# Moving the output-projection weight ternarisation from the last attention group into the first, and respacing the vector engine's work in the last group

A Trainium2 kernel in raw Bass, reviewed for correctness before it was run.

## The reference

~~~python
import numpy as np
import jax
import jax.numpy as jnp
def _softmax(x, axis=-1):
    return jax.nn.softmax(x, axis=axis)
def _gelu(x):
    return jax.nn.gelu(x, approximate=True)
def _silu(x):
    return jax.nn.silu(x)
def _sigmoid(x):
    return jax.nn.sigmoid(x)
def _layernorm(x, axis=-1, eps=1e-05):
    m = jnp.mean(x, axis=axis, keepdims=True)
    v = jnp.var(x, axis=axis, keepdims=True)
    return (x - m) / jnp.sqrt(v + eps)
def _scatter_add(tgt, idx, src, axis=0):
    return tgt.at[idx].add(src)
def _segment_sum(src, seg, n):
    return jax.ops.segment_sum(src, seg, n)
kernel_name = 'mk_seq_preln_d1_jaxref_r8_a8cc95'
def setup_inputs(seed: int=0):
    np.random.seed(seed)
    _w = jnp.asarray
    def _L0_attn_setup():
        import jax, jax.numpy as jnp
        import numpy as np
        DIM = 256
        NUM_HEADS = 16
        NUM_KV_HEADS = 4
        HEAD_DIM = DIM // NUM_HEADS
        Q_SIZE = NUM_HEADS * HEAD_DIM
        KV_SIZE = NUM_KV_HEADS * HEAD_DIM
        GROUP_SIZE = 128
        ROPE_BASE = 10000.0
        RMS_EPS = 1.1920929e-07
        def ternary_linear(x, w, group_size=GROUP_SIZE):
            wb = w.astype(jnp.bfloat16)
            wg = wb.reshape(-1, group_size)
            scale = jnp.clip(jnp.mean(jnp.abs(wg), axis=-1, keepdims=True), 1e-08, None)
            q = jnp.clip(jnp.round(wg / scale), -1.0, 1.0)
            w_ternary = wb + jax.lax.stop_gradient((q * scale).reshape(wb.shape) - wb)
            return x @ w_ternary.astype(x.dtype).T
        def rms_norm(x):
            return x * jax.lax.rsqrt(jnp.mean(x * x, axis=-1, keepdims=True) + RMS_EPS)
        def rope_cos_sin(seq_len, head_dim, base, dtype):
            inv_freq = 1.0 / base ** (jnp.arange(0, head_dim, 2, dtype=jnp.float32) / head_dim)
            t = jnp.arange(seq_len, dtype=jnp.float32)
            freqs = jnp.outer(t, inv_freq)
            return (jnp.cos(freqs)[None, :, None, :].astype(dtype), jnp.sin(freqs)[None, :, None, :].astype(dtype))
        def apply_rotary_emb(x, cos, sin):
            half = x.shape[-1] // 2
            x1, x2 = (x[..., :half], x[..., half:])
            return jnp.concatenate((x1 * cos + x2 * sin, x1 * -sin + x2 * cos), axis=-1)
        key = jax.random.key(seed)
        k1, k2, k3 = jax.random.split(key, 3)
        x = jax.random.normal(k1, (2, 256, DIM), dtype=jnp.float32)
        w_qkv = jax.random.normal(k2, (Q_SIZE + 2 * KV_SIZE, DIM), dtype=jnp.float32) * 0.02
        w_proj = jax.random.normal(k3, (DIM, DIM), dtype=jnp.float32) * 0.02
        q_gain = jnp.full((NUM_HEADS,), 1.0, dtype=jnp.float32)
        return {'x': x, 'w_qkv': w_qkv, 'w_proj': w_proj, 'q_gain': q_gain}
    _L0_attn_in = _L0_attn_setup()
    def _L0_ffn_setup():
        import jax, jax.numpy as jnp
        import numpy as np
        B, S, D = (4, 256, 256)
        E, F = (8, 176)
        FS = 352
        TOP_K = 2
        INIT = 0.02
        key = jax.random.key(seed)
        ks = jax.random.split(key, 8)
        return {'x': jax.random.normal(ks[0], (B, S, D), dtype=jnp.float32), 'w_router': jax.random.normal(ks[1], (D, E), dtype=jnp.float32) * INIT, 'w1': jax.random.normal(ks[2], (E, D, F), dtype=jnp.float32) * INIT, 'w2': jax.random.normal(ks[3], (E, F, D), dtype=jnp.float32) * INIT, 'w3': jax.random.normal(ks[4], (E, D, F), dtype=jnp.float32) * INIT, 'ws1': jax.random.normal(ks[5], (D, FS), dtype=jnp.float32) * INIT, 'ws2': jax.random.normal(ks[6], (FS, D), dtype=jnp.float32) * INIT, 'ws3': jax.random.normal(ks[7], (D, FS), dtype=jnp.float32) * INIT}
    _L0_ffn_in = _L0_ffn_setup()
    _d = {'L0_attn_x': _L0_attn_in['x'], 'L0_attn_w_qkv': _L0_attn_in['w_qkv'], 'L0_attn_w_proj': _L0_attn_in['w_proj'], 'L0_attn_q_gain': _L0_attn_in['q_gain'], 'L0_ffn_w_router': _L0_ffn_in['w_router'], 'L0_ffn_w1': _L0_ffn_in['w1'], 'L0_ffn_w2': _L0_ffn_in['w2'], 'L0_ffn_w3': _L0_ffn_in['w3'], 'L0_ffn_ws1': _L0_ffn_in['ws1'], 'L0_ffn_ws2': _L0_ffn_in['ws2'], 'L0_ffn_ws3': _L0_ffn_in['ws3']}
    _x0 = _d['L0_attn_x']
    _d['L0_attn_x'] = jax.random.normal(jax.random.fold_in(jax.random.key(seed), 1), (1, 2048, 256), dtype=_x0.dtype)
    del _x0
    return _d
def reference(L0_attn_x, L0_attn_w_qkv, L0_attn_w_proj, L0_attn_q_gain, L0_ffn_w_router, L0_ffn_w1, L0_ffn_w2, L0_ffn_w3, L0_ffn_ws1, L0_ffn_ws2, L0_ffn_ws3):
    def _L0_attn_ref(x, w_qkv, w_proj, q_gain):
        import jax, jax.numpy as jnp
        import numpy as np
        DIM = 256
        NUM_HEADS = 16
        NUM_KV_HEADS = 4
        HEAD_DIM = DIM // NUM_HEADS
        Q_SIZE = NUM_HEADS * HEAD_DIM
        KV_SIZE = NUM_KV_HEADS * HEAD_DIM
        GROUP_SIZE = 128
        ROPE_BASE = 10000.0
        RMS_EPS = 1.1920929e-07
        def ternary_linear(x, w, group_size=GROUP_SIZE):
            wb = w.astype(jnp.bfloat16)
            wg = wb.reshape(-1, group_size)
            scale = jnp.clip(jnp.mean(jnp.abs(wg), axis=-1, keepdims=True), 1e-08, None)
            q = jnp.clip(jnp.round(wg / scale), -1.0, 1.0)
            w_ternary = wb + jax.lax.stop_gradient((q * scale).reshape(wb.shape) - wb)
            return x @ w_ternary.astype(x.dtype).T
        def rms_norm(x):
            return x * jax.lax.rsqrt(jnp.mean(x * x, axis=-1, keepdims=True) + RMS_EPS)
        def rope_cos_sin(seq_len, head_dim, base, dtype):
            inv_freq = 1.0 / base ** (jnp.arange(0, head_dim, 2, dtype=jnp.float32) / head_dim)
            t = jnp.arange(seq_len, dtype=jnp.float32)
            freqs = jnp.outer(t, inv_freq)
            return (jnp.cos(freqs)[None, :, None, :].astype(dtype), jnp.sin(freqs)[None, :, None, :].astype(dtype))
        def apply_rotary_emb(x, cos, sin):
            half = x.shape[-1] // 2
            x1, x2 = (x[..., :half], x[..., half:])
            return jnp.concatenate((x1 * cos + x2 * sin, x1 * -sin + x2 * cos), axis=-1)
        bsz, seqlen, dim = x.shape
        qkv = ternary_linear(x, w_qkv)
        q = qkv[..., :Q_SIZE].reshape(bsz, seqlen, NUM_HEADS, HEAD_DIM)
        k = qkv[..., Q_SIZE:Q_SIZE + KV_SIZE].reshape(bsz, seqlen, NUM_KV_HEADS, HEAD_DIM)
        v = qkv[..., Q_SIZE + KV_SIZE:].reshape(bsz, seqlen, NUM_KV_HEADS, HEAD_DIM)
        q, k = (rms_norm(q), rms_norm(k))
        cos, sin = rope_cos_sin(seqlen, HEAD_DIM, ROPE_BASE, q.dtype)
        q = apply_rotary_emb(q, cos, sin)
        k = apply_rotary_emb(k, cos, sin)
        q = q * q_gain.astype(q.dtype)[None, None, :, None]
        groups = NUM_HEADS // NUM_KV_HEADS
        qg = q.reshape(bsz, seqlen, NUM_KV_HEADS, groups, HEAD_DIM)
        scale = 1.0 / jnp.sqrt(jnp.asarray(HEAD_DIM, q.dtype))
        scores = jnp.einsum('bqhgd,bkhd->bhgqk', qg, k) * scale
        causal = jnp.tril(jnp.ones((seqlen, seqlen), dtype=bool))
        scores = jnp.where(causal, scores, jnp.asarray(-jnp.inf, scores.dtype))
        attn = jax.nn.softmax(scores, axis=-1)
        y = jnp.einsum('bhgqk,bkhd->bqhgd', attn, v).reshape(bsz, seqlen, dim)
        return ternary_linear(rms_norm(y), w_proj)
    def _L0_ffn_ref(x, w_router, w1, w2, w3, ws1, ws2, ws3):
        import jax, jax.numpy as jnp
        import numpy as np
        B, S, D = (4, 256, 256)
        E, F = (8, 176)
        FS = 352
        TOP_K = 2
        INIT = 0.02
        b, s, h = x.shape
        xf = x.reshape(-1, h)
        T = xf.shape[0]
        n_experts = w1.shape[0]
        scores = jax.nn.sigmoid(xf @ w_router)
        top_vals, top_idx = jax.lax.top_k(scores, TOP_K)
        top_vals = top_vals / jnp.sum(top_vals, axis=-1, keepdims=True)
        combine = jnp.zeros((T, n_experts), dtype=x.dtype)
        combine = combine.at[jnp.arange(T)[:, None], top_idx].add(top_vals)
        out = jnp.zeros_like(xf)
        for e in range(n_experts):
            he = jax.nn.silu(xf @ w1[e]) * (xf @ w3[e])
            out = out + combine[:, e:e + 1] * (he @ w2[e])
        shared = jax.nn.silu(xf @ ws1) * (xf @ ws3) @ ws2
        return (out + shared).reshape(b, s, h)
    x = L0_attn_x
    x = x + _L0_attn_ref(_layernorm(x, axis=-1), L0_attn_w_qkv, L0_attn_w_proj, L0_attn_q_gain)
    x = x + _L0_ffn_ref(_layernorm(x, axis=-1), L0_ffn_w_router, L0_ffn_w1, L0_ffn_w2, L0_ffn_w3, L0_ffn_ws1, L0_ffn_ws2, L0_ffn_ws3)
    return x
_drawn_inputs = setup_inputs
def setup_inputs(seed=0):
    import zlib
    import numpy as np
    out = dict(_drawn_inputs(seed))
    spreads = {'L0_attn_q_gain': (1.0, 0.2)}
    factors = {'L0_ffn_w_router': 6.733,
     'L0_ffn_w1': 5.934,
     'L0_ffn_w2': 5.832,
     'L0_ffn_w3': 5.827,
     'L0_ffn_ws1': 2.944,
     'L0_ffn_ws2': 2.907,
     'L0_ffn_ws3': 2.899}
    for name, (base, spread) in spreads.items():
        noise = np.random.default_rng([zlib.crc32(name.encode()), seed]).standard_normal(out[name].shape)
        drawn = base * np.exp(spread * noise) if base else spread * noise
        out[name] = jnp.asarray(drawn.astype(out[name].dtype))
    for name, factor in factors.items():
        out[name] = (out[name] * factor).astype(out[name].dtype)
    return out
~~~

## The kernel before

This version passed the check below.

Parts that the change does not touch are left out, as marked.

~~~python
from contextlib import ExitStack
import numpy as np
import concourse.bass as bass
from concourse import mybir
ALU = mybir.AluOpType
ACT = mybir.ActivationFunctionType
AX = mybir.AxisListType.X
F32 = mybir.dt.float32
F32R = mybir.dt.float32r
BF16 = mybir.dt.bfloat16
I32 = mybir.dt.int32
P = 128
T = 2048
D = 256
KD = D // P
NT = T // P
CH = 512
TPC = CH // P
NC = T // CH
NH, NKV, HD = 16, 4, 16
HPG = NH // NKV
QKV = (NH + 2 * NKV) * HD
HS = HPG + 1
QPROD = (0, 0, 0, 1, 1, 2)
KPROD = (0, 1, 2, 0, 1, 0)
KW = len(QPROD) * HD + 2
VW = 32
GROUP = 128
E, F, FS = 8, 176, 352
FI = P // E
ME = F // FI
M_TILES = ME + -(-FS // P)
FALL = E * F + FS
RMS_EPS = 1.1920929e-07
LN_EPS = 1e-05
SCALE = HD ** -0.5
NPB = 4
NSB = 3
LAG = 2
UNITS = [(j, kt) for j in range(NC) for kt in range(TPC * (j + 1))]
NU = len(UNITS)
LAST_OF = [max(u for u, (c, _) in enumerate(UNITS) if c == j) for j in range(NC)]
RPC = 3
ROUNDS = RPC * NC
PIECES = [("up", 0, k, part) for k in range(KD) for part in range(3)]
PIECES += [("down", m0, m1) for m0, m1 in ((0, 4), (4, 8), (8, ME), (ME, M_TILES))]
PIECES += [("up", 1, k, part) for k in range(KD) for part in range(3)]
PIECE_COLS = 4 * D
NEXT_ROUNDS = {26 + r: [("round", 1, r)] for r in range(ROUNDS - 2)}
NEXT_ROUNDS[NU - 1] = [("round", 1, r) for r in (ROUNDS - 2, ROUNDS - 1)]
FIRST_GROUP = {
    1: [("round", 0, r) for r in range(RPC, 2 * RPC)], 4: [("out", 0, 0)],
    8: [("round", 0, 6), ("round", 0, 7)], 9: [("round", 0, 8)], 12: [("out", 0, 1)],
    15: [("round", 0, 9)], 16: [("round", 0, 10)], 17: [("round", 0, 11)], 24: [("out", 0, 2)],
    **{30 + r: [("round", 1, r)] for r in range(ROUNDS - 3)},
    NU - 1: [("round", 1, r) for r in range(ROUNDS - 3, ROUNDS)],
}
MID_GROUP = {1: [("out", 1, 3)], 4: [("out", 0, 0)], 12: [("out", 0, 1)], 24: [("out", 0, 2)], **NEXT_ROUNDS}
LAST_GROUP = {
    1: [("out", 1, 3)], 4: [("out", 0, 0)], 9: [("weights",)], 12: [("out", 0, 1)],
    16: [("step", 0)], 18: [("step", 1)], 20: [("step", 2)], 21: [("step", 3)], 24: [("out", 0, 2)],
    28: [("step", 4)], 30: [("step", 5)], 32: [("step", 6)], 34: [("step", 7)], 36: [("step", 8)],
    NU - 1: [("out", 0, 3)],
}
STEPS = 9
STEP_AT = {1: 0, 3: 1, 4: 2, 5: 3, 8: 4, 10: 5, 11: 6, 13: 7, 14: 8}
def uses(schedule):
    return sum(len(v) for v in schedule.values())
X_FIRST = RPC
X_MID = X_FIRST + uses(FIRST_GROUP)
X_LAST = X_MID + (NKV - 2) * uses(MID_GROUP)
X_FFN = X_LAST + uses(LAST_GROUP)
def tile_rows(m):
    return P if m < M_TILES - 1 else FALL - (M_TILES - 1) * P
def first_col(u):
    j, kt = UNITS[u]
    return max(0, kt - TPC * j) * P
def on_diagonal(u):
    j, kt = UNITS[u]
    return kt >= TPC * j
def build(nc, x, w_qkv, w_proj, q_gain, w_router, w1, w2, w3, ws1, ws2, ws3, rope_cos, rope_sin, out):
    x_t = x.rearrange("a (t p) d -> (a p) t d", p=P)
    out_t = out.rearrange("a (t p) d -> (a p) t d", p=P)
    with ExitStack() as ctx:
        def sb(name, shape, dt, where=ctx):
            return where.enter_context(nc.sbuf_tensor(name, shape, dt))
        def sem(name):
            return ctx.enter_context(nc.semaphore(name))
# ... lines 89 to 96 left out
        shift_parts = sb("shift_parts", [P, 2, NH], BF16)
        wqT = sb("wqT", [P, KD, QKV], F32R)
        wpT = sb("wpT", [P, KD, D], F32R)
        wr_f = sb("wr_f", [P, KD, E], F32)
# ... lines 101 to 103 left out
        mv = sb("mv", [P, NT, 2], F32)
        sm = sb("sm", [P, 5, NT * HS], F32)
        x_aff = sb("x_aff", [P, 2, NT], F32)
        y_sb = sb("y_sb", [P, NT, D], F32)
# ... lines 108 to 128 left out
        hid_lo = sb("hid_lo", [P, 2, CH], F32R, ffn)
        o_f = sb("o_f", [P, TPC, D], F32, ffn)
        ffn.close()
        sb("hold_attention", [P, (2 * HPG * T + 2 * T) // 2 + NPB * HPG * CH], F32)
        prep = ExitStack()
        qkv = sb("qkv", [P, NT, QKV], F32, prep)
        stack = sb("stack", [P, NT, HS, KW], BF16, prep)
        wk_a = sb("wk_a", [P, NT, HS, HD], F32, prep)
        wk_b = sb("wk_b", [P, NT, HS, HD], F32, prep)
        wk_c = sb("wk_c", [P, NT, HS, HD], F32, prep)
        part1 = sb("part1", [P, NT, HS, HD], BF16, prep)
        part2 = sb("part2", [P, NT, HS, HD], BF16, prep)
        x_sb = sb("x_sb", [P, NT, D], F32, prep)
        xT_hi = sb("xT_hi", [P, 2, KD, CH], F32R, prep)
        xT_lo = sb("xT_lo", [P, 2, KD, CH], F32R, prep)
        tern = sb("tern", [P, 2, 3, D], BF16, prep)
        wload = sb("wload", [P, 2, 3, D], F32, prep)
        prep.close()
        w1_hi = sb("w1_hi", [P, KD, FALL], F32R)
        w1_lo = sb("w1_lo", [P, KD, FALL], F32R)
        w3_hi = sb("w3_hi", [P, KD, FALL], F32R)
        w3_lo = sb("w3_lo", [P, KD, FALL], F32R)
        w2_hi = sb("w2_hi", [P, M_TILES, D], F32R)
        w2_lo = sb("w2_lo", [P, M_TILES, D], F32R)
        stage = sb("stage", [P, 2, PIECE_COLS], F32)
        xc_hi = sb("xc_hi", [P, KD, CH], F32R)
        xc_lo = sb("xc_lo", [P, KD, CH], F32R)
        sc = sb("sc", [P, 6, TPC, E], F32)
        comb_b = sb("comb_b", [P, CH], F32)
        ps = ctx.enter_context(nc.psum_tensor("ps", [P, 8, CH], F32))
        O_BANK, X_BANK = 6, 7
        xb = ps[:, X_BANK, :].bitcast(BF16)
        ld_w = [sem("ld_w_qkv"), sem("ld_w_proj")]
        ld_x = [sem(f"ld_x{c}") for c in range(NC)]
        ld_small = sem("ld_small")
# ... lines 164 to 169 left out
        vseq = sem("vseq")
        wb_ready = sem("wb_ready")
        sign_ready = sem("sign_ready")
        tern_ready = sem("tern_ready")
        ternT = sem("ternT")
# ... lines 175 to 201 left out
        h1_ready = sem("h1_ready")
        h3_ready = sem("h3_ready")
        silc_ready = sem("silc_ready")
        sil_ready = sem("sil_ready")
        hid_ready = sem("hid_ready")
        hid_hi_ready = sem("hid_hi_ready")
        hid_lo_ready = sem("hid_lo_ready")
        down_done = sem("down_done")
        of_ready = sem("of_ready")
        def filled(j, m):
            return M_TILES * j + m + 3
        def reusable(j, m):
            return M_TILES * j + m + 1
        def step_use(j, n):
            if isinstance(j, int) and j == 0:
                return X_LAST + [v for u in sorted(LAST_GROUP) for v in LAST_GROUP[u]].index(("step", n)) + 1
            return X_FFN + STEPS * (j - 1) + n + 1
        block = ctx.enter_context(nc.Block())
        @block.sync
        def _(sp):
            sp.sem_inc(st_out, 16)
            sp.dma_start(x_sb[:, 0:TPC, :], x_t[:, 0:TPC, :]).then_inc(ld_x[0], 16)
            sp.dma_start(wload[:, 0, :, :], w_qkv.rearrange("(r p) d -> p r d", p=P)).then_inc(ld_w[0], 16)
            for c in range(1, NC):
                sp.dma_start(x_sb[:, TPC * c:TPC * (c + 1), :], x_t[:, TPC * c:TPC * (c + 1), :]).then_inc(ld_x[c], 16)
            sp.dma_start(gain[:], q_gain.partition_broadcast(P)).then_inc(ld_small, 16)
            sp.dma_start(wr_f[:], w_router.rearrange("(k p) e -> p k e", p=P)).then_inc(ld_small, 16)
            sp.dma_start(cos_sb[:], rope_cos.rearrange("(t p) d -> p t d", p=P)).then_inc(ld_small, 16)
            sp.dma_start(sin_sb[:], rope_sin.rearrange("(t p) d -> p t d", p=P)).then_inc(ld_small, 16)
            sp.dma_start(wload[:, 1, 0:2, :], w_proj.rearrange("(r p) d -> p r d", p=P)).then_inc(ld_w[1], 16)
            sp.wait_ge(s_ready, 2 * NU * (NKV - 1))
            sp.dma_start(res[:], x_t[:, 0:TPC, :]).then_inc(ld_res, 16)
            sp.wait_ge(x_free, X_LAST)
            for n, piece in enumerate(PIECES):
                if n >= 2:
                    sp.wait_ge(piece_done, n - 1)
                buf, done = stage[:, n % 2, :], ld_stage[n % 2]
                if piece[0] == "up":
                    _, w, k, part = piece
                    rows = slice(k * P, (k + 1) * P)
                    if part < 2:
                        e0, e1 = part * E // 2, (part + 1) * E // 2
                        sp.dma_start(buf[:, 0:(e1 - e0) * F].rearrange("p (e f) -> p e f", f=F),
                                     (w1, w3)[w][e0:e1, rows, :].rearrange("e d f -> d e f")).then_inc(done, 16)
                    else:
                        sp.dma_start(buf[:, 0:FS], (ws1, ws3)[w][rows, :]).then_inc(done, 16)
                elif piece[2] <= ME:
                    _, m0, m1 = piece
# ... lines 250 to 267 left out
        def _(pool):
# ... lines 269 to 287 left out
            for c in range(1, NC):
                for t in range(TPC * c, TPC * (c + 1)):
                    ins = nc.gpsimd.tensor_scalar(x_sb[:, t, :], x_sb[:, t, :], x_aff[:, 0, t:t + 1],
                                                  x_aff[:, 1, t:t + 1], ALU.mult, ALU.add)
                ins.then_inc(xn_ready, 1)
            with pool.Fori(0, NKV) as g:
# ... lines 294 to 311 left out
        def _(act):
            def normalise():
                act.wait_ge(aff_ready, 1)
                for t in range(TPC):
                    ins = nc.scalar.activation(x_sb[:, t, :], x_sb[:, t, :], ACT.Identity, bias=x_aff[:, 1, t:t + 1],
                                               scale=x_aff[:, 0, t:t + 1])
                ins.then_inc(xn_ready, 1)
            def high_part_x(c):
                act.wait_ge(xT_psum, c + 1)
                if c >= 2:
                    act.wait_ge(qkv_psum, TPC * (c - 1))
                nc.scalar.copy(xT_hi[:, c % 2], ps[:, 2 * (c % 2):2 * (c % 2) + 2, :]).then_inc(xT_hi_ready, 1)
            def take_qkv(c):
                for t in range(TPC * c, TPC * (c + 1)):
                    act.wait_ge(qkv_psum, t + 1)
                    nc.scalar.copy(qkv[:, t, :], ps[:, 4 + t % 3, 0:QKV]).then_inc(qkv_ready, 1)
            def magnitude_and_sign(n, size):
                line = lambda ap: ap.rearrange("p t h d -> p (t h d)")
                act.wait_ge(wb_ready, n + 1)
                nc.scalar.activation(line(wk_a[:])[:, 0:size], line(part1[:])[:, 0:size], ACT.Abs).then_inc(sign_ready, 1)
                nc.scalar.activation(line(wk_c[:])[:, 0:size], line(part1[:])[:, 0:size], ACT.Sign).then_inc(sign_ready, 1)
            normalise()
            magnitude_and_sign(0, QKV * D // P)
            high_part_x(0)
            act.wait_ge(ternT, 1)
            nc.scalar.copy(wqT[:].rearrange("p k c -> p (k c)"), xb[:, 0:KD * QKV]).then_inc(wT_ready, 1)
            take_qkv(0)
            high_part_x(1)
            for c in range(1, NC):
                if c + 1 < NC:
                    high_part_x(c + 1)
                take_qkv(c)
            def exps(g, u):
                c0 = first_col(u)
                for hf in range(2):
                    n = 2 * u + hf
                    act.wait_ge(s_ready, 2 * NU * g + n + 1)
                    if hf == 0:
                        act.wait_ge(pv_done, NU * g + u + 1)
                    b = 2 * (n % NSB)
                    nc.scalar.activation(prob[:, u % NPB, 2 * hf:2 * hf + 2, c0:CH], ps[:, b:b + 2, c0:CH],
                                         ACT.Exp, scale=SCALE).then_inc(exp_done, 1)
            def high_part(n, j):
                act.wait_ge(x_full, step_use(j, n))
                if n < 2:
                    nc.scalar.copy(yT_hi[:, n % 2, :], ps[:, X_BANK, :]).then_inc(yT_hi_ready, 1)
                else:
                    if n == 4 and not (isinstance(j, int) and j == 0):
                        act.wait_ge(in_hi_ready, j)
                        act.wait_ge(in_lo_ready, j)
                    nc.scalar.copy(xc_hi[:, n % 2, :], ps[:, X_BANK, :]).then_inc(xc_hi_ready, 1)
            def step(n, j):
                if n in (0, 1, 4, 5):
                    high_part(n, j)
                if n == 6:
                    act.wait_ge(logit_ready, j + 1)
                    nc.scalar.activation(sc[:, 1], sc[:, 0], ACT.Exp, scale=-1.0).then_inc(score_ready, 1)
            with act.Fori(0, NKV - 1) as g:
                for u in range(NU):
                    exps(g, u)
            for u in range(NU):
                exps(NKV - 1, u)
                if u == 6:
                    magnitude_and_sign(1, D * D // P)
                for kind, *args in LAST_GROUP.get(u - 2, ()):
                    if kind == "step":
                        step(args[0], 0)
            act.wait_ge(pv_done, NPB + NU * NKV)
            def hand_over(j):
                act.wait_ge(h3_ready, M_TILES * j + 1)
                act.wait_ge(xc_hi_ready, 2 * j + 2)
                nc.scalar.copy(xT2_hi[:], xc_hi[:].bitcast(F32)).then_inc(in_hi_ready, 1)
            def feed_forward(j, following):
                for m in range(M_TILES + 1):
                    if m < M_TILES:
                        r = tile_rows(m)
                        act.wait_ge(h1_ready, M_TILES * j + m + 1)
                        act.wait_ge(hid_ready, reusable(j, m))
                        nc.scalar.activation(sil[0:r, m % 2, :], ps[0:r, m % 2, :], ACT.Silu).then_inc(sil_ready, 1)
                    if m >= 1:
                        q = m - 1
# ... lines 393 to 405 left out
        def _(dve):
# ... lines 407 to 411 left out
            def looped(turn, per_turn):
                chain["before"] = chain["base"] + chain["n"]
                chain["base"], chain["n"] = chain["before"] + turn * per_turn, 0
            def loop_ends(turns, per_turn):
                assert chain["n"] == per_turn, (chain["n"], per_turn)
                chain["base"], chain["n"] = chain["before"] + turns * per_turn, 0
            V = nc.vector
            def rsqrt(n, src, mult, eps):
                a, i, y, t = (sm[:, q, 0:n] for q in (0, 1, 3, 2))
                link(V.tensor_scalar(a, src, mult, eps, ALU.mult, ALU.add))
                link(V.tensor_single_scalar(i.bitcast(I32), a.bitcast(I32), 1, ALU.logical_shift_right))
                link(V.tensor_scalar(y.bitcast(I32), i.bitcast(I32), -1.0, float(0x5f3759df), ALU.mult, ALU.add))
                for _ in range(3):
                    link(V.tensor_tensor(t, y, y, ALU.mult))
                    link(V.scalar_tensor_tensor(t, t, -0.5, a, ALU.mult, ALU.mult))
                    link(V.scalar_tensor_tensor(y, t, 1.5, y, ALU.add, ALU.mult))
                return y
            def ternary(n, rows, meanwhile=lambda: None):
                dve.wait_ge(ld_w[n], 16)
                gr, size = rows * D // GROUP, rows * D
                line = lambda ap: ap.rearrange("p t h d -> p (t h d)")
                w = wload[:, n, 0:rows, :].rearrange("p r d -> p (r d)")
                wt = tern[:, n, 0:rows, :].rearrange("p r d -> p (r d)")
                mag, val, sign = (line(z[:])[:, 0:size] for z in (wk_a, wk_b, wk_c))
                wb, diff = line(part1[:])[:, 0:size], line(part2[:])[:, 0:size]
                scale_b = line(part2[:])[:, size:size + gr]
                by_group = lambda ap: ap.rearrange("p (g c) -> p g c", g=gr)
                total, low, scale_f = sm[:, 0, 0:gr], sm[:, 2, 0:gr], sm[:, 1, 0:gr]
                V.tensor_copy(wb, w).then_inc(wb_ready, 1)
                meanwhile()
                dve.wait_ge(sign_ready, 2 * n + 1)
                link(V.tensor_reduce(total, by_group(mag), AX, ALU.add))
                link(V.tensor_single_scalar(scale_b, total, 1.0 / GROUP, ALU.mult))
                link(V.tensor_single_scalar(scale_b, scale_b, FLOOR, ALU.max))
                V.tensor_copy(scale_f, scale_b)
                link(V.tensor_single_scalar(low, scale_b, 257.0 / 512.0, ALU.mult))
                dve.wait_ge(sign_ready, 2 * n + 2)
                for g in range(gr):
                    c = slice(g * GROUP, (g + 1) * GROUP)
                    ins = V.scalar_tensor_tensor(val[:, c], mag[:, c], low[:, g:g + 1], sign[:, c], ALU.is_gt, ALU.mult)
                link(ins)
                for g in range(gr):
                    c = slice(g * GROUP, (g + 1) * GROUP)
                    ins = V.scalar_tensor_tensor(diff[:, c], val[:, c], scale_f[:, g:g + 1], wb[:, c], ALU.mult,
                                                 ALU.subtract)
                link(ins)
                V.tensor_tensor(wt, wb, diff, ALU.add).then_inc(tern_ready, 1)
            def statistics_x(c0, c1):
                for c in range(c0, c1):
                    dve.wait_ge(ld_x[c], 16)
                    for t in range(TPC * c, TPC * (c + 1)):
                        ins = V.bn_stats(stats[:, t, :], x_sb[:, t, :])
                link(ins)
            def affine_x(c0, c1):
                t0, t1 = TPC * c0, TPC * c1
                for t in range(t0, t1):
                    ins = V.bn_aggr(mv[:, t, :], stats[:, t, :])
                link(ins)
                rs = rsqrt(t1 - t0, mv[:, t0:t1, 1], 1.0, LN_EPS)
                V.tensor_copy(x_aff[:, 0, t0:t1], rs)
                ins = V.scalar_tensor_tensor(x_aff[:, 1, t0:t1], mv[:, t0:t1, 0], -1.0, rs, ALU.mult, ALU.mult)
                ins.then_inc(aff_ready, c1 - c0)
            def low_part_x(c):
                dve.wait_ge(xT_hi_ready, c + 1)
                b = 2 * (c % 2)
                V.tensor_tensor(xT_lo[:, c % 2], ps[:, b:b + 2, :], xT_hi[:, c % 2].bitcast(F32), ALU.subtract
                                ).then_inc(xT_lo_ready, 1)
            statistics_x(0, 1)
            affine_x(0, 1)
            ternary(0, QKV // P, lambda: statistics_x(1, NC))
            low_part_x(0)
            affine_x(1, NC)
            dve.wait_ge(ld_small, 64)
            link(V.tensor_single_scalar(shift[:], gain[:], float(HD), ALU.mult))
            link(V.scalar_tensor_tensor(shift[:], shift[:], -1.0, shift[:], ALU.mult, ALU.min))
            link(V.tensor_copy(shift_parts[:, 0, :], shift[:]))
            link(V.tensor_tensor(shift_parts[:, 1, :], shift[:], shift_parts[:, 0, :], ALU.subtract))
            link(V.tensor_copy(wr[:, :, 0, :], wr_f[:]))
            link(V.tensor_tensor(wr[:, :, 1, :], wr_f[:], wr[:, :, 0, :].bitcast(F32), ALU.subtract))
            half = HD // 2
            def norm_qk(g, t0, t1):
                nt = t1 - t0
                q = qkv[:, t0:t1, bass.ds(g * HPG * HD, HPG * HD)].rearrange("p t (h d) -> p t h d", d=HD)
                k = qkv[:, t0:t1, bass.ds(g * HD + NH * HD, HD)]
                a, b = wk_a[:, t0:t1], wk_b[:, t0:t1]
                V.tensor_tensor(a[:, :, 0:HPG, :], q, q, ALU.mult)
                link(V.tensor_tensor(a[:, :, HPG, :], k, k, ALU.mult))
                n = nt * HS
                link(V.tensor_reduce(sm[:, 4, 0:n], a.rearrange("p t h d -> p (t h) d"), AX, ALU.add))
                rs = rsqrt(n, sm[:, 4, 0:n], 1.0 / HD, RMS_EPS).rearrange("p (t h) -> p t h", h=HS)
                gq = gain[:, bass.ds(g * HPG, HPG)].unsqueeze(1).broadcast_to([P, nt, HPG])
                link(V.tensor_tensor(rs[:, :, 0:HPG], rs[:, :, 0:HPG], gq, ALU.mult))
# ... lines 504 to 506 left out
            def rotate(t0, t1):
                nt = t1 - t0
                a, b, c = wk_a[:, t0:t1], wk_b[:, t0:t1], wk_c[:, t0:t1]
                flat = lambda ap: ap.rearrange("p t h d -> p (t h d)")
                cos = cos_sb[:, t0:t1].unsqueeze(2).broadcast_to([P, nt, HS, HD])
                V.tensor_tensor(a, b, cos, ALU.mult)
# ... lines 513 to 515 left out
                link(ins)
                link(V.tensor_tensor(flat(b), flat(a), flat(c), ALU.add))
            def split(g, t0, t1):
                nt = t1 - t0
                a, b, c, p1, p2 = (z[:, t0:t1] for z in (wk_a, wk_b, wk_c, part1, part2))
                flat = lambda ap: ap.rearrange("p t h d -> p (t h d)")
                link(V.tensor_copy(flat(p1), flat(b)))
                link(V.tensor_tensor(flat(a), flat(b), flat(p1), ALU.subtract))
                link(V.tensor_copy(flat(p2), flat(a)))
                link(V.tensor_tensor(flat(c), flat(a), flat(p2), ALU.subtract))
                parts = (p1, p2, c)
                for n in range(len(QPROD)):
                    V.tensor_copy(stack[:, t0:t1, 0:HPG, n * HD:(n + 1) * HD], parts[QPROD[n]][:, :, 0:HPG, :])
                    V.tensor_copy(stack[:, t0:t1, HPG, n * HD:(n + 1) * HD], parts[KPROD[n]][:, :, HPG, :])
# ... lines 530 to 534 left out
            def next_use():
                xuse["n"] += 1
                dve.wait_ge(x_full, xuse["base"] + xuse["n"])
            def take_rounds(par, r0, r1):
                for r in range(r0, r1):
                    next_use()
# ... lines 541 to 555 left out
            def take_output(g, j):
# ... lines 557 to 563 left out
                ins.then_inc(x_free, 1)
            def output(g, j):
                copy_output(g, j)
                take_output(g, j)
# ... lines 568 to 574 left out
            split(0, 0, TPC)
            take_rounds(0, 0, RPC)
            dve.wait_ge(qkv_ready, NT)
            values(0)
            for c in range(1, NC):
                if c == 1:
                    rotate(TPC * c, TPC * (c + 1))
                split(0, TPC * c, TPC * (c + 1))
                take_rounds(0, RPC * c, RPC * (c + 1))
                if c == 1:
                    norm_qk(0, 2 * TPC, NT)
                    output(0, 0)
                if c < NC - 1:
                    rotate(TPC * (c + 1), TPC * (c + 2))
                if c == 2:
                    output(0, 1)
            norm_qk(1, 0, NT)
            output(0, NC - 2)
            rotate(0, NT)
            split(1, 0, NT)
            take_rounds(1, 0, ROUNDS - 3)
            copy_output(0, NC - 1)
            values(1)
            take_rounds(1, ROUNDS - 3, ROUNDS)
            assert xuse["n"] == X_MID, xuse
            PER_GROUP = 26
            with dve.Fori(1, NKV - 1) as g:
                looped(g - 1, PER_GROUP)
                xuse["base"], xuse["n"] = X_MID + (g - 1) * uses(MID_GROUP), 0
                take_output(g - 1, NC - 1)
                output(g, 0)
                norm_qk(g + 1, 0, NT)
                rotate(0, NT)
                output(g, 1)
                split(g + 1, 0, NT)
                output(g, 2)
                take_rounds((g + 1) % 2, 0, ROUNDS - 2)
                copy_output(g, NC - 1)
                values(g + 1)
                take_rounds((g + 1) % 2, ROUNDS - 2, ROUNDS)
                assert xuse["n"] == uses(MID_GROUP)
                loop_ends(NKV - 2, PER_GROUP)
            xuse["base"], xuse["n"] = X_LAST, 0
            def split_piece(n):
                loads = [1 if p[0] == "up" else E if p[2] <= ME else M_TILES - ME for p in PIECES]
                dve.wait_ge(ld_stage[n % 2], 16 * sum(loads[n % 2:n + 1:2]))
                buf = stage[:, n % 2, :]
                if PIECES[n][0] == "up":
                    _, w, k, part = PIECES[n]
                    hi, lo = ((w1_hi, w1_lo), (w3_hi, w3_lo))[w]
                    if part < 2:
                        he = E // 2
                        src = buf[:, 0:he * F].rearrange("p (e m i) -> p m e i", e=he, i=FI)
                        at = lambda z: z[:, k, 0:E * F].rearrange("p (m e i) -> p m e i", e=E, i=FI)[
                            :, :, part * he:(part + 1) * he]
                    else:
                        src = buf[:, 0:FS]
                        at = lambda z: z[:, k, E * F:FALL]
                    link(V.tensor_copy(at(hi), src))
                    ins = V.tensor_tensor(at(lo), src, at(hi).bitcast(F32), ALU.subtract)
                else:
                    _, m0, m1 = PIECES[n]
                    spans = [(P, m0, m1)] if m1 <= ME else [(P, m0, m1 - 1), (tile_rows(m1 - 1), m1 - 1, m1)]
                    for rows, a, b in spans:
                        src = buf[0:rows, (a - m0) * D:(b - m0) * D].rearrange("p (m d) -> p m d", d=D)
                        link(V.tensor_copy(w2_hi[0:rows, a:b, :], src))
                        ins = V.tensor_tensor(w2_lo[0:rows, a:b, :], src, w2_hi[0:rows, a:b, :].bitcast(F32),
                                              ALU.subtract)
                ins.then_inc(piece_done, 1)
            def rows_of(j):
                return y_sb[:, bass.ds(j * TPC, TPC), :]
            def statistics(rows):
                dve.sem_inc(dve_passed, 1)
                for t in range(TPC):
                    ins = V.bn_stats(stats[:, t, :], rows[:, t, :])
                link(ins)
                dve.sem_inc(dve_passed, 1)
                for t in range(TPC):
                    ins = V.bn_aggr(mv[:, t, :], stats[:, t, :])
                link(ins)
            def rms_y(j):
                for t in range(TPC):
                    ins = V.bn_stats(stats[:, t, :], rows_of(j)[:, t, :])
# ... lines 658 to 660 left out
                link(ins)
                ms = sm[:, 4, 0:TPC]
                link(V.tensor_tensor(ms, mv[:, 0:TPC, 0], mv[:, 0:TPC, 0], ALU.mult))
                link(V.tensor_tensor(ms, ms, mv[:, 0:TPC, 1], ALU.add))
                link(V.tensor_copy(y_scale[:, TPC * j:TPC * (j + 1)], rsqrt(TPC, ms, 1.0, RMS_EPS)))
            def scale_y(j):
# ... lines 667 to 676 left out
            def add_residual(n, j):
# ... lines 678 to 680 left out
                t0 = 2 * (n - 2)
                flat = lambda ap: ap.rearrange("p t d -> p (t d)")
                V.tensor_tensor(flat(rows_of(j)[:, t0:t0 + 2, :]), ps[:, X_BANK, :], flat(res[:, t0:t0 + 2, :]), ALU.add
                                ).then_inc(x_free, 1)
            def scale_x2(j):
                for t in range(TPC):
                    ins = V.tensor_scalar(ys[:, t, :], rows_of(j)[:, t, :], mv[:, t, 0:1], sm[:, 3, t:t + 1],
                                          ALU.subtract, ALU.mult)
                ins.then_inc(x2_ready, 1)
            def logits(j):
                next_use()
                lg = ps[:, X_BANK, 0:TPC * 2 * E].rearrange("p (t c e) -> p t e c", t=TPC, c=2)
                link(V.tensor_reduce(sc[:, 0], lg, AX, ALU.add))
                dve.sem_inc(x_free, 1)
                dve.sem_inc(logit_ready, 1)
            def combine(j):
                dve.wait_ge(score_ready, j + 1)
                s = sc[:, 2]
                link(V.tensor_single_scalar(s, sc[:, 1], 1.0, ALU.add))
                link(V.reciprocal(s, s))
                mine = s.unsqueeze(3).broadcast_to([P, TPC, E, E])
# ... lines 702 to 704 left out
                link(V.tensor_tensor(cmp_[:, 1], cmp_[:, 1], below[:].unsqueeze(1).broadcast_to([P, TPC, E, E]),
                                     ALU.mult))
                link(V.tensor_tensor(cmp_[:, 0], cmp_[:, 0], cmp_[:, 1], ALU.add))
                link(V.tensor_reduce(sc[:, 3], cmp_[:, 0], AX, ALU.add))
                link(V.tensor_single_scalar(sc[:, 3], sc[:, 3], 1.5, ALU.is_lt))
                link(V.tensor_tensor(sc[:, 4], sc[:, 3], s, ALU.mult))
                link(V.tensor_reduce(sm[:, 4, 0:TPC], sc[:, 4], AX, ALU.add))
                link(V.reciprocal(sm[:, 4, 0:TPC], sm[:, 4, 0:TPC]))
                V.tensor_tensor(sc[:, 5], sc[:, 4], sm[:, 4, 0:TPC].unsqueeze(2).broadcast_to([P, TPC, E]),
                                ALU.mult).then_inc(comb_ready, 1)
            def take_combine(n, j):
                next_use()
                if n == 7:
                    V.tensor_copy(combT[:], ps[0:E, X_BANK, :]).then_inc(x_free, 1)
                else:
                    if not isinstance(j, int):
                        dve.wait_ge(silc_ready, ME * j)
                    V.tensor_copy(comb_b[:], ps[:, X_BANK, :]).then_inc(x_free, 1)
            def hand_over(j):
                dve.wait_ge(h3_ready, M_TILES * j + 1)
                V.tensor_copy(xT2_lo[:], xc_lo[:].bitcast(F32)).then_inc(in_lo_ready, 1)
            g = NKV - 1
            take_output(g - 1, NC - 1)
            output(g, 0)
            ternary(1, D // P)
            for n in range(3):
                split_piece(n)
            next_use()
            V.tensor_copy(wpT[:].rearrange("p k c -> p (k c)"), xb[:, 0:KD * D]).then_inc(x_free, 1)
            for n in (3, 4):
                split_piece(n)
            output(g, 1)
            rms_y(0)
            scale_y(0)
            low_part(0, 0)
            split_piece(5)
            split_piece(6)
            low_part(1, 0)
            split_piece(7)
            add_residual(2, 0)
            split_piece(8)
            add_residual(3, 0)
            split_piece(9)
            rms_y(1)
            output(g, 2)
            dve.wait_ge(x_free, step_use(0, 3))
            statistics(rows_of(0))
            rsqrt(TPC, mv[:, 0:TPC, 1], 1.0, LN_EPS)
            scale_x2(0)
            low_part(4, 0)
            split_piece(10)
            low_part(5, 0)
            split_piece(11)
            logits(0)
            combine(0)
            take_combine(7, 0)
            split_piece(12)
            take_combine(8, 0)
            for n in range(13, len(PIECES)):
                split_piece(n)
            output(g, 3)
            assert xuse["n"] == uses(LAST_GROUP)
            hand_over(0)
            rms_y(2)
            rms_y(3)
            def feed_forward(j, following):
                for m in range(M_TILES + 1):
                    if m < M_TILES:
                        r = tile_rows(m)
                        if m < ME:
                            dve.wait_ge(silc_ready, ME * j + m + 1)
                            a = silc[:, m % 2, :]
                        else:
                            dve.wait_ge(sil_ready, filled(j, m))
                            a = sil[0:r, m % 2, :]
                        dve.wait_ge(h3_ready, M_TILES * j + m + 2)
                        dve.wait_ge(hid_hi_ready, reusable(j, m))
                        dve.wait_ge(hid_lo_ready, reusable(j, m))
                        V.tensor_tensor(hid[0:r, m % 2, :], a, ps[0:r, 2 + m % 2, :], ALU.mult).then_inc(hid_ready, 1)
                    if m >= 1:
                        q = m - 1
# ... lines 786 to 815 left out
                V.tensor_tensor(o_f[:].rearrange("p t d -> p (t d)"), ps[:, 4:6, :].rearrange("p b c -> p (b c)"),
                                rows_of(j).rearrange("p t d -> p (t d)"), ALU.add).then_inc(of_ready, 1)
            PER_CHUNK = 25
            with dve.Fori(0, NC - 1) as j:
# ... lines 820 to 825 left out
        def _(pe):
            M = nc.tensor.matmul
# ... lines 828 to 834 left out
            pe.wait_ge(consts, 12)
            def turn_ternary(n, rows):
                pe.wait_ge(tern_ready, n + 1)
                for k in range(KD):
                    for r in range(rows):
                        o = (k * rows + r) * P
                        ins = nc.tensor.transpose(xb[:, o:o + P], tern[:, n, r, k * P:(k + 1) * P], ident_b[:])
                return ins
            def turn_x(c):
                pe.wait_ge(xn_ready, c + 1)
# ... lines 845 to 851 left out
            def project(c):
# ... lines 853 to 856 left out
                for t in range(TPC * c, TPC * (c + 1)):
# ... lines 858 to 860 left out
                    for part in (xT_hi, xT_lo):
                        for k in range(KD):
                            o = (t % TPC) * P
                            ins = M(ps[:, 4 + t % 3, 0:QKV], part[:, c % 2, k, o:o + P], wqT[:, k, :],
                                    start=(n == 0), stop=(n == 2 * KD - 1))
                            n += 1
                    ins.then_inc(qkv_psum, 1)
            turn_x(0)
            turn_ternary(0, QKV // P).then_inc(ternT, 1)
            project(0)
            turn_x(1)
# ... lines 872 to 907 left out
            def times_values(g, u):
# ... lines 909 to 914 left out
                if on_diagonal(u):
                    pe.wait_ge(mask_done, len(diagonal) * g + diagonal.index(u) + 1)
                else:
                    pe.wait_ge(exp_done, NSB + 2 * NU * g + 2 * (u + 1))
# ... lines 919 to 973 left out
            def exchange(g, schedule, q, parts_next):
                for kind, *args in schedule.get(q, ()):
# ... lines 976 to 979 left out
                    elif kind == "round":
                        turn_round(args[1], 1 + args[1] // RPC)
                    elif kind == "weights":
                        pe.wait_ge(tern_ready, 2)
                        next_use()
                        turn_ternary(1, D // P).then_inc(x_full, 1)
                    else:
                        step(args[0], 0)
            def attend(g, schedule, following, parts_next=None):
                for q in range(NU):
                    u = q + LAG
# ... lines 991 to 1013 left out
            assert xuse["n"] == uses(LAST_GROUP)
            pe.wait_ge(piece_done, len(PIECES))
            def up(j, m):
                r = tile_rows(m)
# ... lines 1018 to 1057 left out
_INS = {
# ... lines 1059 to 1062 left out
FLOOR = 2.0 ** -27 * 1.34375
def rope_tables():
    inv = (np.float32(1.0) / np.float32(10000.0) ** (np.arange(0, HD, 2, dtype=np.float32) / np.float32(HD)))
    angle = np.outer(np.arange(T, dtype=np.float32), inv.astype(np.float32)).astype(np.float32)
    c, s = np.cos(angle).astype(np.float32), np.sin(angle).astype(np.float32)
    return np.concatenate([c, c], 1), np.concatenate([s, -s], 1)
def kernel(**inputs):
    import concourse.bacc as _bacc
# ... lines 1071 to 1073 left out
    def give(name, a):
        a = np.ascontiguousarray(a)
        arrays[f"in_{name}"] = a
        args[name] = nc.dram_tensor(f"in_{name}", a.shape, mybir.dt.from_np(a.dtype), kind="ExternalInput").ap()
# ... lines 1078 to 1082 left out
    args["out"] = nc.dram_tensor("out", (1, T, D), F32, kind="ExternalOutput").ap()
    build(nc, **args)
    r = _run(nc, [arrays], core_ids=[0])
    return r.results[0]["out"]
~~~

## The change

The change takes the rounding, magnitude, sign and ternary steps for `w_proj` out of the busy last attention group. Rounding and the ScalarE parts run during preparation, and the scales and ternary values fill gaps between the transposed rounds of group 1. The spent `wload` buffer holds the magnitudes and signs, and a small `wb_proj` tile holds the rounded weights, so nothing stays live in `wk_*` or `part*`. The PE transposes the finished weights at unit 2 of the last group, and the `rms_y` and `split_piece` calls are spread so that VectorE has less work after the last output.

~~~diff
--- before.py
+++ after.py
@@ -56,9 +56,9 @@
     NU - 1: [("round", 1, r) for r in range(ROUNDS - 3, ROUNDS)],
 }
 MID_GROUP = {1: [("out", 1, 3)], 4: [("out", 0, 0)], 12: [("out", 0, 1)], 24: [("out", 0, 2)], **NEXT_ROUNDS}
 LAST_GROUP = {
-    1: [("out", 1, 3)], 4: [("out", 0, 0)], 9: [("weights",)], 12: [("out", 0, 1)],
+    1: [("out", 1, 3)], 4: [("out", 0, 0)], 2: [("weights",)], 12: [("out", 0, 1)],
     16: [("step", 0)], 18: [("step", 1)], 20: [("step", 2)], 21: [("step", 3)], 24: [("out", 0, 2)],
     28: [("step", 4)], 30: [("step", 5)], 32: [("step", 6)], 34: [("step", 7)], 36: [("step", 8)],
     NU - 1: [("out", 0, 3)],
 }
@@ -142,8 +142,9 @@
         xT_hi = sb("xT_hi", [P, 2, KD, CH], F32R, prep)
         xT_lo = sb("xT_lo", [P, 2, KD, CH], F32R, prep)
         tern = sb("tern", [P, 2, 3, D], BF16, prep)
         wload = sb("wload", [P, 2, 3, D], F32, prep)
+        wb_proj = sb("wb_proj", [P, 2 * D], BF16, prep)
         prep.close()
         w1_hi = sb("w1_hi", [P, KD, FALL], F32R)
         w1_lo = sb("w1_lo", [P, KD, FALL], F32R)
         w3_hi = sb("w3_hi", [P, KD, FALL], F32R)
@@ -215,8 +216,15 @@
         def step_use(j, n):
             if isinstance(j, int) and j == 0:
                 return X_LAST + [v for u in sorted(LAST_GROUP) for v in LAST_GROUP[u]].index(("step", n)) + 1
             return X_FFN + STEPS * (j - 1) + n + 1
+        def line(ap):
+            return ap.rearrange("p t h d -> p (t h d)")
+        def weight_parts(n, size):
+            wb = (line(part1[:]), wb_proj[:])[n]
+            mag = (line(wk_a[:]), wload[:, 0, :, :].rearrange("p r d -> p (r d)"))[n]
+            sign = wload[:, n, :, :].rearrange("p r d -> p (r d)")
+            return wb[:, 0:size], mag[:, 0:size], sign[:, 0:size]
         block = ctx.enter_context(nc.Block())
         @block.sync
         def _(sp):
             sp.sem_inc(st_out, 16)
@@ -325,12 +333,12 @@
                 for t in range(TPC * c, TPC * (c + 1)):
                     act.wait_ge(qkv_psum, t + 1)
                     nc.scalar.copy(qkv[:, t, :], ps[:, 4 + t % 3, 0:QKV]).then_inc(qkv_ready, 1)
             def magnitude_and_sign(n, size):
-                line = lambda ap: ap.rearrange("p t h d -> p (t h d)")
+                wb, mag, sign = weight_parts(n, size)
                 act.wait_ge(wb_ready, n + 1)
-                nc.scalar.activation(line(wk_a[:])[:, 0:size], line(part1[:])[:, 0:size], ACT.Abs).then_inc(sign_ready, 1)
-                nc.scalar.activation(line(wk_c[:])[:, 0:size], line(part1[:])[:, 0:size], ACT.Sign).then_inc(sign_ready, 1)
+                nc.scalar.activation(mag, wb, ACT.Abs).then_inc(sign_ready, 1)
+                nc.scalar.activation(sign, wb, ACT.Sign).then_inc(sign_ready, 1)
             normalise()
             magnitude_and_sign(0, QKV * D // P)
             high_part_x(0)
             act.wait_ge(ternT, 1)
@@ -340,8 +348,9 @@
             for c in range(1, NC):
                 if c + 1 < NC:
                     high_part_x(c + 1)
                 take_qkv(c)
+            magnitude_and_sign(1, D * D // P)
             def exps(g, u):
                 c0 = first_col(u)
                 for hf in range(2):
                     n = 2 * u + hf
@@ -370,10 +379,8 @@
                 for u in range(NU):
                     exps(g, u)
             for u in range(NU):
                 exps(NKV - 1, u)
-                if u == 6:
-                    magnitude_and_sign(1, D * D // P)
                 for kind, *args in LAST_GROUP.get(u - 2, ()):
                     if kind == "step":
                         step(args[0], 0)
             act.wait_ge(pv_done, NPB + NU * NKV)
@@ -425,27 +432,29 @@
                     link(V.tensor_tensor(t, y, y, ALU.mult))
                     link(V.scalar_tensor_tensor(t, t, -0.5, a, ALU.mult, ALU.mult))
                     link(V.scalar_tensor_tensor(y, t, 1.5, y, ALU.add, ALU.mult))
                 return y
-            def ternary(n, rows, meanwhile=lambda: None):
+            def round_weights(n, rows):
                 dve.wait_ge(ld_w[n], 16)
+                wb, _, _ = weight_parts(n, rows * D)
+                V.tensor_copy(wb, wload[:, n, 0:rows, :].rearrange("p r d -> p (r d)")).then_inc(wb_ready, 1)
+            def group_scales(n, rows):
                 gr, size = rows * D // GROUP, rows * D
-                line = lambda ap: ap.rearrange("p t h d -> p (t h d)")
-                w = wload[:, n, 0:rows, :].rearrange("p r d -> p (r d)")
-                wt = tern[:, n, 0:rows, :].rearrange("p r d -> p (r d)")
-                mag, val, sign = (line(z[:])[:, 0:size] for z in (wk_a, wk_b, wk_c))
-                wb, diff = line(part1[:])[:, 0:size], line(part2[:])[:, 0:size]
+                _, mag, _ = weight_parts(n, size)
                 scale_b = line(part2[:])[:, size:size + gr]
-                by_group = lambda ap: ap.rearrange("p (g c) -> p g c", g=gr)
                 total, low, scale_f = sm[:, 0, 0:gr], sm[:, 2, 0:gr], sm[:, 1, 0:gr]
-                V.tensor_copy(wb, w).then_inc(wb_ready, 1)
-                meanwhile()
                 dve.wait_ge(sign_ready, 2 * n + 1)
-                link(V.tensor_reduce(total, by_group(mag), AX, ALU.add))
+                link(V.tensor_reduce(total, mag.rearrange("p (g c) -> p g c", g=gr), AX, ALU.add))
                 link(V.tensor_single_scalar(scale_b, total, 1.0 / GROUP, ALU.mult))
                 link(V.tensor_single_scalar(scale_b, scale_b, FLOOR, ALU.max))
                 V.tensor_copy(scale_f, scale_b)
                 link(V.tensor_single_scalar(low, scale_b, 257.0 / 512.0, ALU.mult))
+            def ternary(n, rows):
+                gr, size = rows * D // GROUP, rows * D
+                wb, mag, sign = weight_parts(n, size)
+                wt = tern[:, n, 0:rows, :].rearrange("p r d -> p (r d)")
+                val, diff = line(wk_b[:])[:, 0:size], line(part2[:])[:, 0:size]
+                low, scale_f = sm[:, 2, 0:gr], sm[:, 1, 0:gr]
                 dve.wait_ge(sign_ready, 2 * n + 2)
                 for g in range(gr):
                     c = slice(g * GROUP, (g + 1) * GROUP)
                     ins = V.scalar_tensor_tensor(val[:, c], mag[:, c], low[:, g:g + 1], sign[:, c], ALU.is_gt, ALU.mult)
@@ -477,11 +486,15 @@
                 V.tensor_tensor(xT_lo[:, c % 2], ps[:, b:b + 2, :], xT_hi[:, c % 2].bitcast(F32), ALU.subtract
                                 ).then_inc(xT_lo_ready, 1)
             statistics_x(0, 1)
             affine_x(0, 1)
-            ternary(0, QKV // P, lambda: statistics_x(1, NC))
+            round_weights(0, QKV // P)
+            statistics_x(1, NC)
+            group_scales(0, QKV // P)
+            ternary(0, QKV // P)
             low_part_x(0)
             affine_x(1, NC)
+            round_weights(1, D // P)
             dve.wait_ge(ld_small, 64)
             link(V.tensor_single_scalar(shift[:], gain[:], float(HD), ALU.mult))
             link(V.scalar_tensor_tensor(shift[:], shift[:], -1.0, shift[:], ALU.mult, ALU.min))
             link(V.tensor_copy(shift_parts[:, 0, :], shift[:]))
@@ -591,9 +604,13 @@
             norm_qk(1, 0, NT)
             output(0, NC - 2)
             rotate(0, NT)
             split(1, 0, NT)
-            take_rounds(1, 0, ROUNDS - 3)
+            take_rounds(1, 0, 4)
+            group_scales(1, D // P)
+            take_rounds(1, 4, 6)
+            ternary(1, D // P)
+            take_rounds(1, 6, ROUNDS - 3)
             copy_output(0, NC - 1)
             values(1)
             take_rounds(1, ROUNDS - 3, ROUNDS)
             assert xuse["n"] == X_MID, xuse
@@ -724,15 +741,12 @@
                 dve.wait_ge(h3_ready, M_TILES * j + 1)
                 V.tensor_copy(xT2_lo[:], xc_lo[:].bitcast(F32)).then_inc(in_lo_ready, 1)
             g = NKV - 1
             take_output(g - 1, NC - 1)
-            output(g, 0)
-            ternary(1, D // P)
-            for n in range(3):
-                split_piece(n)
             next_use()
             V.tensor_copy(wpT[:].rearrange("p k c -> p (k c)"), xb[:, 0:KD * D]).then_inc(x_free, 1)
-            for n in (3, 4):
+            output(g, 0)
+            for n in range(5):
                 split_piece(n)
             output(g, 1)
             rms_y(0)
             scale_y(0)
@@ -744,29 +758,30 @@
             add_residual(2, 0)
             split_piece(8)
             add_residual(3, 0)
             split_piece(9)
-            rms_y(1)
             output(g, 2)
             dve.wait_ge(x_free, step_use(0, 3))
             statistics(rows_of(0))
             rsqrt(TPC, mv[:, 0:TPC, 1], 1.0, LN_EPS)
             scale_x2(0)
+            rms_y(1)
             low_part(4, 0)
             split_piece(10)
             low_part(5, 0)
             split_piece(11)
+            split_piece(12)
             logits(0)
             combine(0)
             take_combine(7, 0)
-            split_piece(12)
+            split_piece(13)
+            rms_y(2)
             take_combine(8, 0)
-            for n in range(13, len(PIECES)):
-                split_piece(n)
+            split_piece(14)
+            split_piece(15)
             output(g, 3)
             assert xuse["n"] == uses(LAST_GROUP)
             hand_over(0)
-            rms_y(2)
             rms_y(3)
             def feed_forward(j, following):
                 for m in range(M_TILES + 1):
                     if m < M_TILES:
~~~

## The check

The check is the build for the chip, then a run in the instruction-level simulator with its race detector on. The run must end, and the outputs must be finite and agree with the reference within bounds. The ways it can end:

A. it passes
B. a data race: two accesses to the same memory (SBUF, PSUM or DRAM) that nothing orders, a PSUM bank conflict among them
C. a semaphore race: a wait that different increments can meet, or an increment or clear that is not ordered with a wait and can change what the wait sees
D. deadlock or hang: instructions wait on each other for ever, whether the build finds the cycle, the simulator stops, or the run times out
E. NaN or inf turns up in an output or on the way
F. wrong values: finite, but they differ from the reference by more than the check allows
G. a read of memory that was never written or still holds another tile's data, or an access out of bounds
H. the build refuses the kernel: no space, an operand or instruction that the hardware rules do not allow, or a check of the builder such as low-precision accumulation
I. the chip stops the program with an error

## The review, before the run

**Space and overlays.** In bytes from the start of `prep`, `tern` is at 93504, `wload` at 96576 and `wb_proj` at 102720 to 103744. The feed-forward set laid over them ends at 104192, so the new tile adds no space. `stage` (84992–93184) lies below `tern`. `xc_hi`, `xc_lo`, `sc` and `comb_b` do cover `tern`, `wload` and `wb_proj`, but they are first written from step 4 on, after the PE has turned the weights. Safe.

**`wload` reuse.**
- Sign 0 overwrites `wload[:, 0]` after `wb_ready` 1, when the rounding copy has read it.
- Magnitude 1 overwrites it after `wb_ready` 2. That increment follows `ternary(0)`, whose `val` reads are linked.
- Sign 1 overwrites `wload[:, 1]` after that same increment.

Safe.

**Semaphores.** `sign_ready` runs 1 to 4 against waits 1, 2, 3, 4. `wb_ready` and `tern_ready` run to 2. ScalarE's new wait for `wb_ready` 2 depends on `round_weights(1)`, which precedes any VectorE wait on sign 1, so there is no cycle.

**Scratch across the gap.** `sm[:, 1]` and `sm[:, 2]` must live from `group_scales(1)` to `ternary(1)`. Only `take_rounds(1, 4, 6)` lies between, and its role is to empty the transposed rounds. `wk_b` and `part2` are dead after `split(1, 0, NT)`. `diff` takes 0:512 of `part2` and `scale_b` takes 512:516. Safe.

**X bank order.** The PE schedule is now out at 1, weights at 2, out at 4. VectorE takes them in that order. `step_use` sorts the keys and still finds step 0 fifth. The use counts do not change. The copy that frees `O_BANK` for chunk 1 comes after a weights turn the PE has already issued. Safe.

**Moved `rms_y(1)` and `rms_y(2)`.** Their rows of `y_sb` were written by outputs with later links in between. `rms_y(1)` rewrites `mv` and `sm[:, 3]`, which `scale_x2(0)` reads, but the link on `bn_stats` comes first. Safe.

**`rms_y(3)`, the least trusted place.** The tail is now `output(g, 3)`, `hand_over(0)`, `rms_y(3)`. The last write of `y_sb` rows 12–15 in `take_output` carries only `ins.then_inc(x_free, 1)`.

The count `PER_GROUP = 26` supports this. By the visible code and its likely hidden lines, `norm_qk` has 16 links, `rotate` 2 and `split` 4. That leaves one link for each of the four `take_output` calls, most likely on the reciprocal before the multiply.

`hand_over(0)` waits only for `h3_ready` 1 and issues an unlinked copy. Then `V.bn_stats(stats[:, t, :], rows_of(j)[:, t, :])` reads those rows.

In the old version all of `rms_y(2)`, with its links, stood between the write and this read. Moving it up removed them.

The `h3_ready` wait does not appear to order the pair. After its turn for `output(g, 3)`, the PE's next visible need for `x_free` is step 0 of chunk 1, at m = 1. A hidden PE wait could close the gap, but none is visible.

The Trainium skill's VectorE page says that the drain between VectorE instructions does not make a same-engine read after write safe. The kernel otherwise follows that: it links each dependent step, and even has `dve.wait_ge(x_free, step_use(0, 3))` before `statistics`. A detector that needs a semaphore here should report a race on `y_sb`. A wait on `x_free` for `X_FFN`, or a linked instruction before `rms_y(3)`, would close it.

**Numerics and shapes.** The arithmetic of the ternary path is the same. The sizes 768 and 512 fit every view.

A 0.29, B 0.62, C 0.03, D 0.02, E 0.01, F 0.01, G 0.01, H 0.01, I 0.00

Forecast: B

## The result

The version failed with a data race.

~~~text
RaceCondition: Single-core race (core 0)
READ(y_sb) without proper synchronization with prior op WRITE(y_sb) which is DVE instruction #646, but this READ is only synchronized with DVE instructions through #645.
Prior Instruction I-2584 : DVE TensorTensor wait:S[vseq]>=277 out=[dt.float32@y_sb_set+3264:[[4096, 128], [1, 64]]] in=[dt.float32@ps_set+3584:[[4096, 128], [32, 4], [1, 16]], dt.float32@rec_set:[[16, 128], [1, 4], [0, 16]]] op=AluOpType.mult 
Current Instruction I-2590 : DVE BNStats out=[dt.float32@stats_set:[[96, 128], [1, 6]]] in=[dt.float32@y_sb_set+3072:[[4096, 128], [1, 256]]] 
~~~

## The repair

A later version passed the same check. Against the failing version:

~~~diff
--- before.py
+++ after.py
@@ -775,18 +775,19 @@
             take_combine(7, 0)
             split_piece(13)
             rms_y(2)
             take_combine(8, 0)
             split_piece(14)
             split_piece(15)
             output(g, 3)
             assert xuse["n"] == uses(LAST_GROUP)
             hand_over(0)
+            dve.wait_ge(x_free, X_FFN)
             rms_y(3)
             def feed_forward(j, following):
                 for m in range(M_TILES + 1):
                     if m < M_TILES:
                         r = tile_rows(m)
                         if m < ME:
                             dve.wait_ge(silc_ready, ME * j + m + 1)
                             a = silc[:, m % 2, :]
                         else:
~~~

## Why

**The fault.** The change moves `rms_y(2)` up between `split_piece(13)` and `take_combine(8, 0)`. VectorE's tail is then:

`output(g, 3)` … `hand_over(0)` … `rms_y(3)`

The tool's addresses place both accesses. One partition of `y_sb` holds 16 × 256 = 4096 elements.

- The write is at offset 3264 = 12 × 256 + 192 and is 64 elements wide. That is token tile 12, columns 192 to 255, which is head group g = 3. Its PSUM input starts at 3584 = 7 × 512, which is `X_BANK`. So I-2584 is the multiply for the first token tile in `take_output(3, 3)`.
- The read is at offset 3072 = 12 × 256 and is 256 elements wide. So I-2590 is `V.bn_stats(stats[:, t, :], rows_of(j)[:, t, :])` for t = 0 in `rms_y(3)`.

The multiply waits on `vseq>=277`, which orders it behind an earlier linked instruction. It raises nothing on `vseq` that a later reader awaits. The only increment shown at the end of `take_output` is `ins.then_inc(x_free, 1)`, and VectorE does not wait on `x_free` between that multiply and the read.

`hand_over(0)` waits for `h3_ready` 1 and then issues an unlinked copy. The tool says that the read is synchronised "only … through #645", and the write is #646. So neither the `h3_ready` wait nor any unprinted PE wait carries the ordering. #645 is probably the linked reciprocal, but its line is not printed.

The gap of six from I-2584 to I-2590 fits four multiplies, one wait and the copy. That is a reading of the numbers, not something the tool states.

In the earlier version `rms_y(2)` stood between `hand_over(0)` and `rms_y(3)`. It carries several `link(...)` calls, each on a later VectorE instruction. Waiting on any of them put the multiplies in the past, and that version passed. The ordering came from an unrelated call, and moving that call took it away.

**The repair.** The one added line is `dve.wait_ge(x_free, X_FFN)` before `rms_y(3)`. The counts are:

- `X_FIRST` = 3
- `FIRST_GROUP` has 24 uses, so `X_MID` = 27
- `MID_GROUP` has 16 uses, so `X_LAST` = 27 + 2 × 16 = 59
- `LAST_GROUP` has 15 uses, so `X_FFN` = 74

As far as the printed lines show, VectorE gives back each X-bank use with one increment of `x_free`. The 74th is then the one on the last multiply of `take_output(3, 3)`. A later increment belongs to chunk 1 and comes after this point in VectorE's own order, so nothing else can satisfy the wait early.

The awaited instruction is already ahead in the same queue, so the wait cannot deadlock. It is a true ordering of the producer before the reader, not a way of hiding the pair from the detector. The repaired version passed.

**What has nothing to do with it.** The repair touches none of the following: `wb_proj`, the reuse of `wload`, the move of `("weights",)` to unit 2, and the split of `ternary` into `round_weights`, `group_scales` and `ternary`. It also leaves `rms_y(1)` and `rms_y(2)` where the change put them, although the move of `rms_y(2)` is what took the ordering away. All of these passed with the one line added.

**Not settled.** Whether restoring the old place of `rms_y(2)` alone would also pass is not run.

## On a chip

Harm looks unlikely but is not excluded. The Trainium skill's VectorE page says the drain does not make a same-engine read after write safe, yet it also measured that one intervening VectorE instruction removed the stale read, and here the `hand_over(0)` copy stands between the last multiply and the first `bn_stats`. That measurement is of other instruction pairs and is no guarantee; a stale read would spoil the RMS statistics of the last chunk, and no chip run is shown.

## The review in hindsight

The review named the pair, the buffer, the rows and the letter. The deciding step was to ask what still stood between `take_output` and `rms_y(3)` once `rms_y(2)` had moved: "Moving it up removed them."

It backed this by using `PER_GROUP = 26` to infer that `take_output` has one link, probably not on the multiply. It then rejected `h3_ready` as an ordering. The tool's "only synchronized with DVE instructions through #645" agrees that no awaited link stood on the multiply and that `h3_ready` did not order the pair. The wait it proposed, on `x_free` for `X_FFN`, is the line that the repair adds.

It spoke of the last write of rows 12–15, which does carry the `x_free` increment, while the tool named the multiply of tile 12, the first of those rows. The cause and the cure are the same.

It also cited the page's warning on the drain without the page's remark that one intervening instruction removed the effect. That bears on the chip, not on the forecast.

## What to carry to other kernels

When a call is moved within one engine's stream, list the writes before its old place and the reads after it, and find what orders each pair now. The moved call's own semaphore links may have been the only ordering. A wait on another engine's semaphore orders such a pair only if that engine's increment itself depends on the write, directly or through a later instruction of the writing engine, so trace that dependency. Where the last write already raises a counted semaphore, waiting for its exact count before the read is a direct cure, provided that no other increment can bring the semaphore to that count before the write is done.
